# A change to a kernel

A Trainium2 kernel in raw Bass. Each change is traced through the code before it is run; then its result is given, and at the end why.

## The inputs

From the reference program:

~~~python
kernel_name = 'mk_flamingo_gated_d1_seqx_r4_4e9aef'
~~~

The reference program's inputs, by name, type and shape:

~~~text
x: float32 [8, 256, 256]
ctx_1024: float32 [8, 256, 256]
g_xattn: float32 [1]
g_ffn: float32 [1]
L0_xattn_Wq: float32 [256, 256]
L0_xattn_bq: float32 [256]
L0_xattn_Wk: float32 [256, 256]
L0_xattn_bk: float32 [256]
L0_xattn_Wv: float32 [256, 256]
L0_xattn_bv: float32 [256]
L0_xattn_Wo: float32 [256, 256]
L0_xattn_bo: float32 [256]
L0_ffn_cn_w1: float32 [256, 256]
L0_ffn_cn_b1: float32 [256]
L0_ffn_cn_w2: float32 [256, 128]
L0_ffn_cn_b2: float32 [128]
L0_ffn_cn_w3: float32 [128, 64]
L0_ffn_cn_b3: float32 [64]
L0_ffn_cn_w4: float32 [64, 1]
L0_ffn_cn_b4: float32 [1]
L0_ffn_gc_w1: float32 [256, 128]
L0_ffn_gc_b1: float32 [128]
L0_ffn_gc_w2: float32 [128, 64]
L0_ffn_gc_b2: float32 [64]
L0_ffn_gc_w3: float32 [64, 1]
L0_ffn_gc_b3: float32 [1]
L0_ffn_adaptive_range: float32 [1]
~~~

## The kernel

This version passes the check below. Parts that the changes do not touch are left out, as marked.

~~~python
import concourse.bass as bass
from concourse import mybir
from contextlib import ExitStack
FP32 = mybir.dt.float32
F32R = mybir.dt.float32r
ALU = mybir.AluOpType
ACT = mybir.ActivationFunctionType
AX = mybir.AxisListType
P = 128
B, S, D = 8, 256, 256
H = 16
DK = D // H
C = D // P
TC = S // P
HC = H // C
G = H // 4
SLOT = 32
# ... lines 18 to 23 stand in the diff
STEPS = B + len(STAGES) - 1
LOOP = (4, 8)
LOAD_LOOP = (2, 6)
class At:
    def __init__(self, base, turn=None):
        self.base, self.turn, self.u = base, turn, base % 2
    def n(self):
        return self.base if self.turn is None else self.turn * 2 + self.base
    def back(self, n):
# ... lines 33 to 39 left out
    def __init__(self, base, turn=None):
        self.base, self.turn = base, turn
# ... lines 42 to 54 left out
def build(nc, x, ctx_in, g_xattn, g_ffn, wq, bq, wk, bk, wv, bv, wo, bo,
          w1, b1, w2, b2, w3, b3, w4, b4, gw1, gb1, gw2, gb2, gw3, gb3, arange, out):
    with ExitStack() as stack:
        def sb(name, shape, dt=FP32):
            return stack.enter_context(nc.sbuf_tensor(name, shape, dt))
        def sem(name):
            return stack.enter_context(nc.semaphore(name))
        ident = sb("ident", [P, P])
        ones = sb("ones", [P, P])
        half_neg = sb("half_neg", [P, TC])
        eps = sb("eps", [P, TC])
        w_t = sb("w_t", [P, 4, C, D])
        w1_sb = sb("w1_sb", [P, C, D])
# ... lines 68 to 74 stand in the diff
        gw3_rep = sb("gw3_rep", [64, P])
# ... lines 76 to 82 stand in the diff
        gb1_sb = sb("gb1_sb", [P, 1])
        gb2_sb = sb("gb2_sb", [64, 1])
# ... lines 85 to 100 stand in the diff
        k_hi = sb("k_hi", [P, 2, C, S], F32R)
        k_lo = sb("k_lo", [P, 2, C, S], F32R)
        q_st = [sb(f"q_st{u}", [P, H, S], F32R) for u in range(2)]
        k_st = [sb(f"k_st{u}", [P, H, S], F32R) for u in range(2)]
        v_sl = sb("v_sl", [P, 2, TC, H, SLOT])
        neg_max = sb("neg_max", [P, C, HC, TC])
        max_parts = sb("max_parts", [P, C, 2, HC, TC], F32R)
# ... lines 108 to 140 stand in the diff
            k_ready k_hi_done k_lo_done q_ready q_hi_done q_lo_done v_ready v_done
            s1_ready s1_maxed max_hi_done max_parts_done max_tp_ready max_t_copied
# ... lines 143 to 149 stand in the diff
        stacked = [[sem(f"stacked{u}{c}") for c in range(C)] for u in range(2)]
        max_stored = [[sem(f"max_stored{u}{c}") for c in range(C)] for u in range(2)]
        weight_in = [sem(f"weight_in{i}") for i in range(4)]
        stored_u = [sem(f"stored{u}") for u in range(2)]
        (ident_done, half_neg_done, params_in, gates_in, small_in, bias_in, ones_stored, w_tp_ready, w_t_copied, tanh_done,
         prep_done, gates_ready, k0_zeroed, k1_zeroed, q0_zeroed, q1_zeroed, w4_zeroed, ones_done, v_zeroed, v_ones, aggr_done, rstd_added, rstd_done, xn_done,
         c_tp_ready, c_t_copied, x_tp_ready, x_t_copied,
         k_ready, k_hi_done, k_lo_done, q_ready, q_hi_done, q_lo_done, v_ready, v_done,
         s1_ready, s1_maxed, max_hi_done, max_parts_done, max_tp_ready, max_t_copied,
# ... lines 159 to 165 stand in the diff
            [("c_t", "A", c_t_copied, 1, 1), ("k", "A", k_lo_done, 2, 2), ("x_t", "A", x_t_copied, 1, 1),
             ("q", "A", q_lo_done, 2, 2), ("max0", "B", max_t_copied, 2, 1), ("v", "B", v_done, 1, 1)],
        ]
        def free_bank(pe, step, use):
# ... lines 170 to 172 left out
            for back in range(1, 2 * len(order) + 1):
                name, stage, signal, per, more = order[(i - back) % len(order)]
                ago = Step(step.base - (0 if back <= i else 1 if back <= i + len(order) else 2), step.turn)
                at = ago.batch(stage)
                if at is not None:
                    pe.wait_ge(signal, at.count(per, more))
                    break
# ... lines 180 to 185 stand in the diff
        def _(sp):
            def load(at):
                if at.turn is not None or at.base >= 2:
                    sp.wait_ge(xn_done, at.back(2).count(1, 1))
                    sp.wait_ge(c_tp_ready, at.back(2).count(1, 1))
# ... lines 191 to 195 left out
            def stack_parts(at, c):
                first = at.turn is None and at.base < 2
                heads = slice(c * HC, (c + 1) * HC)
                if c == 1:
                    if not first:
                        sp.wait_ge(st_ready, at.back(2).count(16, 16))
# ... lines 202 to 265 left out
        def _(pool):
# ... lines 267 to 304 left out
            def step(st):
                a, d = st.batch("A"), st.batch("D")
                if a:
                    pool.wait_ge(aggr_done, a.count(2, 2))
                    nc.gpsimd.tensor_tensor(var_eps[:, :], mean_var[:, :, 1], eps[:, :], ALU.add).then_inc(rstd_added, 1)
# ... lines 310 to 313 left out
                if d:
                    pool.wait_ge(gates_ready, 1)
                    if d.turn is not None or d.base >= 1:
                        pool.wait_ge(x2_done, d.count(1, 0))
# ... lines 318 to 324 stand in the diff
                    pool.wait_ge(rstd2_added, d.count(1, 1))
                    nc.gpsimd.tensor_tensor(rstd2[:, :], var_eps2[:, :], half_neg[:, :], ALU.pow).then_inc(rstd2_done, 1)
# ... lines 327 to 332 stand in the diff
            def transpose_weight(i, psum):
                w = W_ORDER[i]
                pe.wait_ge(weight_in[w], 16)
                for ci in range(C):
                    for co in range(C):
                        last = nc.tensor.transpose(psum[:, ci * D + co * P:ci * D + (co + 1) * P],
                                                   w_raw[:, w, co, ci * P:(ci + 1) * P], ident[:, :])
                last.then_inc(w_tp_ready, 1)
            for i in range(2):
                transpose_weight(i, misc[i])
            def transposes(psum, src, ready):
                for c in range(C):
                    for t in range(TC):
                        last = nc.tensor.transpose(psum[:, c * S + t * P:c * S + (t + 1) * P],
                                                   src[:, t, c * P:(c + 1) * P], ident[:, :])
                last.then_inc(ready, 1)
            def project(psum, w, src, ready):
                for co in range(C):
                    for ci in range(C):
                        last = nc.tensor.matmul(psum[:, co * S:(co + 1) * S], w_t[:, w, ci, co * P:(co + 1) * P],
# ... lines 353 to 382 left out
            def times_values(c, j):
# ... lines 384 to 389 left out
                for i in range(4):
                    last = nc.tensor.matmul(pv_bank[g % 2][SLOT * i:SLOT * (i + 1), 0:S],
                                            v_sl[:, c.u, t, 4 * g + i, :], probs[:, j % 2, i, :],
                                            start=(t == 0), stop=(t == TC - 1))
                last.then_inc(pv_done, 1)
            def transpose_max(st, at, c):
                pe.wait_ge(max_parts_done, at.count(2, c + 1))
                psum = free_bank(pe, st, f"max{c}")
                nc.tensor.transpose(psum[0:2 * HC * TC, 0:P],
                                    max_parts[:, c, :, :, :].bitcast(FP32).rearrange("p a h t -> p (a h t)"),
                                    ident[:, :]).then_inc(max_tp_ready, 1)
            def transpose_outputs(st, d, half):
                pe.wait_ge(o_t_copied, d.count(4, 2 * half + 2))
                psum = free_bank(pe, st, "o_a" if half == 0 else "o_b")
                for t in range(TC):
                    for i in range(2):
# ... lines 406 to 411 stand in the diff
                transposes(misc[1], c_in[:, 0, :, :], c_tp_ready)
                pe.wait_ge(xn_done, 1)
                transposes(query_bank(a), xn, x_tp_ready)
                pe.wait_ge(c_t_copied, 1)
                project(misc[1], 1, c_t[:, 0, :, :], k_ready)
# ... lines 417 to 422 left out
            def step(st):
# ... lines 424 to 427 left out
                for j in range(8):
# ... lines 429 to 460 left out
                    if j == 4 and d:
                        pe.wait_ge(o_nt_copied, d.count(1, 1))
                        psum = free_bank(pe, st, "y")
                        for t in range(TC):
                            for ci in range(C):
                                last = nc.tensor.matmul(psum[:, t * D:(t + 1) * D], o_nt[:, ci, t * P:(t + 1) * P],
                                                        w_t[:, 3, ci, :], start=(ci == 0), stop=(ci == C - 1))
                        last.then_inc(y_ready, 1)
                    if j == 5 and b:
                        transpose_max(st, b, 0)
                    if j == 6 and b:
                        pe.wait_ge(c_t_copied, b.count(1, 1))
                        psum = free_bank(pe, st, "v")
                        for t in range(TC):
                            for ci in range(C):
                                last = nc.tensor.matmul(psum[:, t * D:(t + 1) * D], c_t[:, b.u, ci, t * P:(t + 1) * P],
                                                        w_t[:, 2, ci, :], start=(ci == 0), stop=(ci == C - 1))
                        last.then_inc(v_ready, 1)
# ... lines 479 to 496 stand in the diff
                    pe.wait_ge(g2_done, n)
                for ci in range(C):
                    last = nc.tensor.matmul(l2_bank[:, :], w2_sb[:, ci, :], h1[n % 2][:, ci, :],
                                            start=(ci == 0), stop=(ci == C - 1))
                last.then_inc(l2_ready, 1)
            def layer3(n):
                pe.wait_ge(g2_done, n + 1)
                if n >= 1:
                    pe.wait_ge(g3_done, n)
                for half in range(2):
                    last = nc.tensor.matmul(l3_bank[64 * half:64 * (half + 1), 0:S], w3_sb[:, :],
                                            h2[n % 2][:, half * S:(half + 1) * S], start=True, stop=True)
                last.then_inc(l3_ready, 1)
            def layer4(n):
# ... lines 511 to 557 stand in the diff
                act.dma_start(w_raw[:, i, :, :], w.rearrange("(c p) i -> p c i", p=P)).then_inc(weight_in[i], 16)
            def copy_weight(i, psum):
                w = W_ORDER[i]
                act.wait_ge(w_tp_ready, i + 1)
                src = psum[:, :].rearrange("p (a n) -> p a n", a=2 * C)
                dst = w_t[:, w, :, :].rearrange("p a (c n) -> p (a c) n", c=C)
                if w < 2:
                    src = src.rearrange("p a (h r) -> p a h r", r=DK)
                    dst = dst.rearrange("p a (r h) -> p a h r", r=DK)
# ... lines 567 to 572 stand in the diff
                act.wait_ge(ready, at.count(1, 1))
                for c in range(C):
                    nc.scalar.activation(dst[:, at.u, c, :], psum[:, c * S:(c + 1) * S], ACT.Identity,
                                         bias=bqk[:, i, c:c + 1]).then_inc(done, 1)
            def copy_x_t(a):
                act.wait_ge(x_tp_ready, a.count(1, 1))
                nc.scalar.copy(x_t[:, :, :].rearrange("p c s -> p (c s)"), query_bank(a)[:, :]).then_inc(x_t_copied, 1)
            def copy_max(at, c, m):
                act.wait_ge(max_tp_ready, at.count(2, c + 1))
                if at.turn is not None or at.base >= 1:
                    last = at.back(1)
                    act.wait_ge(max_stored[last.u][c], last.count_of_parity(16))
                nc.scalar.copy(max_t[c][:, :], misc[m][0:2 * HC * TC, 0:P]).then_inc(max_t_copied, 1)
            def copy_outputs(at, g):
                act.wait_ge(pv_done, at.count(8, 2 * g + 2))
                nc.scalar.copy(o_t[:, at.u, g, :], pv_bank[g % 2][:, 0:S]).then_inc(o_t_copied, 1)
            def step(st):
                a, b, c, d = (st.batch(x) for x in STAGES)
                for j in range(8):
# ... lines 592 to 615 left out
                    if j == 3 and d:
                        act.wait_ge(o_nt_ready, d.count(1, 1))
                        nc.scalar.copy(o_nt[:, :, :].rearrange("p c s -> p (c s)"), misc[0][:, :]).then_inc(o_nt_copied, 1)
# ... lines 619 to 624 left out
                    if j == 7 and d:
                        act.wait_ge(x2_tp_ready, d.count(1, 1))
                        for ci in range(C):
# ... lines 628 to 633 stand in the diff
                if st.turn is None and st.base == 2:
                    act.wait_ge(gates_in, 16 * 6)
                    nc.scalar.activation(tanh_g[:, :], scal[:, 0:2], ACT.Tanh).then_inc(tanh_done, 1)
            run_steps(act, step)
            def gelu1(n):
                for co in range(C):
# ... lines 640 to 646 stand in the diff
                if n >= 2:
                    act.wait_ge(l3_ready, n - 1)
                nc.scalar.activation(h2[n % 2], l2_bank[:, :], ACT.Gelu, bias=b2_sb[:, :]).then_inc(g2_done, 1)
            def gelu3(n):
                act.wait_ge(l3_ready, n + 1)
                if n >= 2:
                    act.wait_ge(l4_ready, n - 1)
# ... lines 654 to 679 stand in the diff
            nc.vector.memset(k_st[1][64:P, :, :].bitcast(FP32), 0.0).then_inc(k1_zeroed, 1)
            def prepare_values():
                nc.vector.memset(v_sl[:, :, :, :, DK:SLOT].rearrange("p u t h e -> p (u t h) e"), 0.0).then_inc(v_zeroed, 1)
                dve.wait_ge(v_zeroed, 1)
# ... lines 684 to 700 stand in the diff
                    nc.vector.tensor_reduce(neg_max[:, j // 4, 2 * (j % 4):2 * (j % 4) + 2, t],
                                            s1_bank[t][:, :].rearrange("p (e s) -> p e s", e=2),
                                            AX.X, ALU.max, negate=True).then_inc(s1_maxed, 1)
            def split_max(at, c):
                dve.wait_ge(s1_maxed, at.count(16, 8 * (c + 1)))
# ... lines 706 to 711 left out
                nc.vector.tensor_tensor(lo, nm, hi.bitcast(FP32), ALU.subtract).then_inc(max_parts_done, 1)
            def project_lo(at, i, hi, lo, hi_done, done, psum):
                dve.wait_ge(hi_done, at.count(2, 2))
                for c in range(C):
                    nc.vector.scalar_tensor_tensor(lo[:, at.u, c, :], psum[:, c * S:(c + 1) * S], bqk[:, i, c:c + 1],
                                                   hi[:, at.u, c, :].bitcast(FP32), ALU.add, ALU.subtract).then_inc(done, 1)
            def norm_outputs(d, half):
                dve.wait_ge(o_tp_ready, d.count(2, half + 1))
                src = misc[0][:, :].rearrange("p (t h e) -> p t h e", t=TC, e=SLOT)
                rd = rden[:, :, :, :].rearrange("p t g i -> p t (g i)")
                nc.vector.reciprocal(rd, src[:, :, :, DK]).then_inc(rden_done, 1)
                dve.wait_ge(rden_done, d.count(2, half + 1))
                if half == 0 and (d.turn is not None or d.base >= 1):
                    dve.wait_ge(o_nt_ready, d.count(1, 0))
# ... lines 726 to 731 stand in the diff
                dve.drain()
                for t in range(TC):
                    nc.vector.bn_aggr(out_mean_var[:, t, :], out_stats[:, t, :]).then_inc(done, 1)
            def step(st):
                a, b, c, d = (st.batch(x) for x in STAGES)
                x_of = lambda t: x_in[:, bass.ds(a.n(), 1), t, :].rearrange("p b d -> p (b d)")
                x2_of = lambda t: x2[:, bass.ds(d.n(), 1), t, :].rearrange("p b d -> p (b d)")
                for j in range(8):
# ... lines 740 to 745 left out
                    if j == 1 and a:
# ... lines 747 to 752 left out
                        last.then_inc(xn_done, 1)
# ... lines 754 to 760 left out
                    if j == 5 and d:
                        dve.wait_ge(y_ready, d.count(1, 1))
                        dve.wait_ge(xb_done, d.count(2, 2))
                        nc.vector.scalar_tensor_tensor(x2[:, bass.ds(d.n(), 1), :, :].rearrange("p b t d -> p (b t d)"),
                                                       misc[0][:, :], tanh_g[:, 0:1], x_b[:, :, :].rearrange("p t d -> p (t d)"),
                                                       ALU.mult, ALU.add).then_inc(x2_done, 1)
                        dve.drain()
                        statistics(x2_of, stats2, mean_var2, aggr2_done)
                    if j == 6 and d:
                        dve.wait_ge(rstd2_done, d.count(1, 1))
                        for t in range(TC):
# ... lines 772 to 777 stand in the diff
                        norm_outputs(d, 0)
                    if j == 2 and d:
                        norm_outputs(d, 1)
                    if j == 6 and b:
                        dve.wait_ge(v_ready, b.count(1, 1))
                        if b.turn is None and b.base == 0:
                            dve.wait_ge(v_ones, 1)
# ... lines 785 to 790 stand in the diff
                    if st.base == 2:
                        prepare_gates()
                    if st.base == 3:
                        prepare_ffn()
            run_steps(dve, step)
# ... lines 796 to 823 stand in the diff
        'L0_ffn_cn_w4', 'L0_ffn_cn_b4', 'L0_ffn_gc_w1', 'L0_ffn_gc_b1', 'L0_ffn_gc_w2', 'L0_ffn_gc_b2',
# ... lines 825 to 840 left out
~~~

## The check

Each version is built for the chip and then run in the instruction-level simulator with its race detector on. The run must end, and the outputs must be finite and agree with the reference within bounds. A version can fail by a data race, a semaphore race, a deadlock, NaN or inf, wrong values, a read of memory that it has not written, or a refusal by the build. The simulator fills memory that was never written with NaN and refuses most reads of bytes that still belong to an earlier tile.

## Change 1, to the kernel above

~~~diff
--- before.py
+++ after.py
@@ -18,6 +18,7 @@
 PARTS = 4 * DK
 CYCLES = 3
 PAIRS = B // 2
+TP = 2 * TC
 N2 = 2 * S
 EPS = 1e-5
 STAGES = "ABCD"
@@ -68,7 +69,8 @@
         w2_sb = sb("w2_sb", [P, C, P])
         w3_sb = sb("w3_sb", [P, 64])
         w4_col = sb("w4_col", [P, 2])
-        w4_rep = sb("w4_rep", [P, 2, P])
+        uv_hi = sb("uv_hi", [P, C, 2 * D], F32R)
+        uv_lo = sb("uv_lo", [P, C, 2 * D], F32R)
         gw1_sb = sb("gw1_sb", [P, C, P])
         gw2_sb = sb("gw2_sb", [P, 64])
         gw3_col = sb("gw3_col", [64, 1])
@@ -76,7 +78,6 @@
         bqk = sb("bqk", [P, 2, C])
         bv_bc = sb("bv_bc", [P, D])
         bo_bc = sb("bo_bc", [P, D])
-        thbo = sb("thbo", [P, D])
         b1_sb = sb("b1_sb", [P, C])
         b2_sb = sb("b2_sb", [P, 1])
         b3_sb = sb("b3_sb", [P, 1])
@@ -85,16 +86,18 @@
         scal = sb("scal", [P, 5])
         tanh_g = sb("tanh_g", [P, 2])
         half_b = sb("half_b", [P, 2])
-        sign = sb("sign", [P, 1])
+        sign = sb("sign", [P, 2])
         gain = sb("gain", [P, 3])
         x_in = sb("x_in", [P, B, TC, D])
-        c_in = sb("c_in", [P, 2, TC, D])
+        front = sb("front", [P, 4 * TC * D])
+        c_in, xn, x_t = front[:, 0:2 * TC * D], front[:, 2 * TC * D:3 * TC * D], front[:, 3 * TC * D:4 * TC * D]
+        c_in = c_in.rearrange("p (u t d) -> p u t d", u=2, t=TC)
+        xn = xn.rearrange("p (t d) -> p t d", t=TC)
+        x_t = x_t.rearrange("p (c s) -> p c s", c=C)
         stats = sb("stats", [P, TC, 6])
         mean_var = sb("mean_var", [P, TC, 2])
         var_eps = sb("var_eps", [P, TC])
         rstd = sb("rstd", [P, TC])
-        xn = sb("xn", [P, TC, D])
-        x_t = sb("x_t", [P, C, S])
         c_t = sb("c_t", [P, 2, C, S])
         q_hi = sb("q_hi", [P, 2, C, S], F32R)
         q_lo = sb("q_lo", [P, 2, C, S], F32R)
@@ -108,33 +111,50 @@
         max_t = [sb(f"max_t{c}", [2 * HC * TC, P], F32R) for c in range(C)]
         probs = sb("probs", [P, 2, 4, S])
         o_t = sb("o_t", [P, 2, G, S])
+        back = sb("back", [P, 4 * TC * D])
+        o_n, x_b, x2n = (back[:, i * TC * D:(i + 1) * TC * D].rearrange("p (t d) -> p t d", t=TC) for i in range(3))
+        o_nt = back[:, 3 * TC * D:4 * TC * D].rearrange("p (c s) -> p c s", c=C)
         rden = sb("rden", [P, TC, 2, 4])
-        o_n = sb("o_n", [P, TC, D])
-        o_nt = sb("o_nt", [P, C, S])
-        x_b = sb("x_b", [P, TC, D])
         stats2 = sb("stats2", [P, TC, 6])
         mean_var2 = sb("mean_var2", [P, TC, 2])
         var_eps2 = sb("var_eps2", [P, TC])
         rstd2 = sb("rstd2", [P, TC])
-        x2n = sb("x2n", [P, TC, D])
         x2 = sb("x2", [P, B, TC, D])
         w_raw = x2[:, 0:4, :, :]
+        mean_all = sb("mean_all", [P, B, TC])
+        rstd_all = sb("rstd_all", [P, B, TC])
         state = sb("state", [P, C, B, S])
+        uv_more = sb("uv_more", [P, TP, 2 * D])
         sums = sb("sums", [P, C, B])
-        h1 = [x_in[:, 2 * u:2 * u + 2, :, :].rearrange("p c t d -> p c (t d)") for u in range(2)]
-        twist = [x_in[:, 4 + 2 * u:6 + 2 * u, :, :].rearrange("p c t d -> p c (t d)") for u in range(2)]
-        h2 = [v_sl[:, 0, u, :, :].rearrange("p h e -> p (h e)") for u in range(2)]
-        tz = [v_sl[:, 1, u, :, :].rearrange("p h e -> p (h e)") for u in range(2)]
-        coup = [probs[:, 0, 2 * u:2 * u + 2, :].rearrange("p a s -> p (a s)") for u in range(2)]
+        h1 = [v_sl[:, u, :, :, :].rearrange("p t h e -> p t (h e)") for u in range(2)]
+        h2 = [probs[:, 0, 2 * u:2 * u + 2, :].rearrange("p a s -> p (a s)") for u in range(2)]
         h3 = [probs[:, 1, u, :] for u in range(2)]
-        fin = [o_t[:, 0, 2 * u:2 * u + 2, :] for u in range(2)]
+        mixed = [w_t[:, 2 * u:2 * u + 2, :, :].rearrange("p a c d -> p (a c) d") for u in range(2)]
+        mixed += [back[:, u * TP * D:(u + 1) * TP * D].rearrange("p (k d) -> p k d", k=TP) for u in range(2)]
+        xr = [o_t[:, u, 0:2, :] for u in range(2)]
+        tw = [o_t[:, u, 2:4, :] for u in range(2)]
+        fin = [c_t[:, u, :, :] for u in range(2)]
+        uv = [x_in[:, 0:4, :, :].rearrange("p b t d -> p b (t d)"), front[:, :].rearrange("p (k n) -> p k n", k=TP), uv_more[:, :, :],
+              x_in[:, 4:8, :, :].rearrange("p b t d -> p b (t d)")]
+        x_parts = [[t[:, c, :, :].rearrange("p u s -> p (u s)") for c in range(C)] for t in (q_hi, q_lo, k_hi, k_lo)]
+        x_hi, x_lo = x_parts[0::2], x_parts[1::2]
+        tz = sb("tz", [P, CYCLES * PAIRS, 2, TC])
+        coup = sb("coup", [P, CYCLES * PAIRS, 2, TC])
+        minus_c1 = sb("minus_c1", [P, PAIRS, 2, TC])
+        alpha2 = sb("alpha2", [P, PAIRS, 2, TC])
+        beta2 = sb("beta2", [P, PAIRS, 2, TC])
+        g_alpha2 = sb("g_alpha2", [P, PAIRS, 2, TC])
+        g_beta2 = sb("g_beta2", [P, PAIRS, 2, TC])
+        prod = sb("prod", [P, PAIRS, 4, 2, TC])
+        g_alpha3 = sb("g_alpha3", [P, PAIRS, 2, TC])
+        g_beta3 = sb("g_beta3", [P, PAIRS, 2, TC])
         gh1 = sb("gh1", [P, B])
         gh2 = sb("gh2", [64, B])
         gz = sb("gz", [P, B])
         base_c = sb("base_c", [P, B])
         bank = [stack.enter_context(nc.psum_tensor(f"bank{i}", [P, 512], FP32)) for i in range(8)]
         st_bank, s1_bank, pv_bank, misc = bank[0:2], bank[2:4], bank[4:6], bank[6:8]
-        l1_bank, l2_bank, l3_bank, l4_bank = [bank[0:2], bank[2:4]], bank[4], bank[5], bank[6]
+        l1_bank, uv_bank, l2_bank, l3_bank, l4_bank, gl_bank = bank[0:2], bank[2:4], bank[4], bank[5], bank[6], bank[7]
         names = """ident_done half_neg_done params_in gates_in small_in bias_in ones_stored w_tp_ready w_t_copied tanh_done
             prep_done gates_ready k0_zeroed k1_zeroed q0_zeroed q1_zeroed w4_zeroed ones_done v_zeroed v_ones aggr_done rstd_added rstd_done xn_done
             c_tp_ready c_t_copied x_tp_ready x_t_copied
@@ -143,7 +163,7 @@
             st_ready exp_done pv_done o_t_copied o_tp_ready rden_done o_normed o_nt_ready o_nt_copied
             xb_done y_ready x2_done aggr2_done rstd2_added rstd2_done x2n_done x2_tp_ready state_ready
             l1_ready g1_done l2_ready g2_done l3_ready g3_done l4_ready tanh_z_done coup_done
-            twist_done moved_done gl_ready gl_done base_done fin_tp_ready fin_done""".split()
+            x_hi_done x_parts_done uv_ready uv_done mixed_done xr_done tw_done gl_ready gl_done base_done fin_half fin_done stats_kept""".split()
         sem_of = {n: sem(n) for n in names}
         x_loaded = [sem(f"x_loaded{u}") for u in range(2)]
         c_loaded = [sem(f"c_loaded{u}") for u in range(2)]
@@ -159,7 +179,8 @@
          st_ready, exp_done, pv_done, o_t_copied, o_tp_ready, rden_done, o_normed, o_nt_ready, o_nt_copied,
          xb_done, y_ready, x2_done, aggr2_done, rstd2_added, rstd2_done, x2n_done, x2_tp_ready,
          state_ready, l1_ready, g1_done, l2_ready, g2_done, l3_ready, g3_done, l4_ready, tanh_z_done, coup_done,
-         twist_done, moved_done, gl_ready, gl_done, base_done, fin_tp_ready, fin_done) = [sem_of[n] for n in names]
+         x_hi_done, x_parts_done, uv_ready, uv_done, mixed_done, xr_done, tw_done, gl_ready, gl_done, base_done, fin_half,
+         fin_done, stats_kept) = [sem_of[n] for n in names]
         USES = [
             [("max1", "C", max_t_copied, 2, 2), ("o_a", "D", o_normed, 2, 1), ("o_b", "D", o_normed, 2, 2),
              ("o_nt", "D", o_nt_copied, 1, 1), ("y", "D", x2_done, 1, 1), ("x2_t", "D", state_ready, 2, 2)],
@@ -180,6 +201,11 @@
             return misc[m]
         def query_bank(a):
             return misc[0] if a.turn is None and a.base == 0 else misc[1]
+        def uv_work(st, j):
+            if st.turn is not None or st.base < B + 1:
+                return None
+            pair, part = divmod((st.base - B - 1) * 8 + j, TP + 1)
+            return (pair, part - 1 if part else None)
         W_ORDER = (1, 0, 2, 3)
         block = stack.enter_context(nc.Block())
         @block.sync
@@ -318,7 +344,7 @@
                     b = bass.ds(d.n(), 1)
                     for t in range(TC):
                         ins = nc.gpsimd.tensor_tensor(x_b[:, t, :], x_in[:, b, t, :].rearrange("p b d -> p (b d)"),
-                                                      thbo[:, :], ALU.add)
+                                                      bo_bc[:, :], ALU.add)
                         ins.then_inc(xb_done, 1)
                     pool.wait_ge(aggr2_done, d.count(2, 2))
                     nc.gpsimd.tensor_tensor(var_eps2[:, :], mean_var2[:, :, 1], eps[:, :], ALU.add).then_inc(rstd2_added, 1)
@@ -327,6 +353,21 @@
                 if st.turn is None and st.base < 3:
                     (zero_rest, load_gates, load_ffn)[st.base]()
             run_steps(pool, step)
+            Q = D // 4
+            pool.wait_ge(o_tp_ready, 2 * B)
+            pool.wait_ge(stats_kept, B)
+            for b in range(B):
+                if b >= 2:
+                    pool.wait_ge(fin_done, b - 1)
+                for t in range(TC):
+                    last = nc.gpsimd.tensor_scalar(xr[b % 2][:, t, :], x2[:, b, t, :], mean_all[:, b, t:t + 1],
+                                                   rstd_all[:, b, t:t + 1], ALU.subtract, ALU.mult)
+                last.then_inc(xr_done, 1)
+                pool.wait_ge(xr_done, b + 1)
+                for to, of, factor in ((0, 2, 1.0), (1, 3, -1.0), (2, 0, -1.0), (3, 1, 1.0)):
+                    last = nc.gpsimd.tensor_scalar(tw[b % 2][:, :, to * Q:(to + 1) * Q], xr[b % 2][:, :, of * Q:(of + 1) * Q],
+                                                   factor, None, ALU.mult)
+                last.then_inc(tw_done, 1)
         @block.tensor
         def _(pe):
             pe.wait_ge(ident_done, 2)
@@ -406,6 +447,21 @@
                         last = nc.tensor.transpose(psum[:, (2 * t + i) * P:(2 * t + i + 1) * P],
                                                    o_t[:, d.u, 2 * half + i, t * P:(t + 1) * P], ident[:, :])
                 last.then_inc(o_tp_ready, 1)
+            def products(p, k):
+                n = TP * p + k
+                if n == 0:
+                    pe.wait_ge(s1_maxed, 16 * B)
+                if k == 0:
+                    pe.wait_ge(x_parts_done, 2 * (p + 1))
+                if n >= 2:
+                    pe.wait_ge(uv_done, n - 1)
+                i = 0
+                for x_part, w_part in ((x_hi, uv_hi), (x_hi, uv_lo), (x_lo, uv_hi)):
+                    for ci in range(C):
+                        last = nc.tensor.matmul(uv_bank[n % 2][:, :], x_part[p % 2][ci][:, k * P:(k + 1) * P],
+                                                w_part[:, ci, :], start=(i == 0), stop=(i == 3 * C - 1))
+                        i += 1
+                last.then_inc(uv_ready, 1)
             def first_projections(a):
                 pe.wait_ge(c_loaded[0], 16)
                 pe.wait_ge(w_t_copied, 2)
@@ -479,18 +535,25 @@
                     if j == 7 and d:
                         pe.wait_ge(x2n_done, d.count(1, 1))
                         transposes(free_bank(pe, st, "x2_t"), x2n, x2_tp_ready)
+                    work = uv_work(st, j)
+                    if work and work[1] is not None:
+                        products(*work)
             run_steps(pe, step)
-            def layer1(n, co):
+            def layer1(n):
                 p = n % PAIRS
-                if n >= PAIRS:
-                    pe.wait_ge(moved_done, 2 * (n - PAIRS) + 2)
-                if n >= 2:
-                    pe.wait_ge(g1_done, 2 * (n - 2) + co + 1)
-                for ci in range(C):
-                    last = nc.tensor.matmul(l1_bank[n % 2][co][:, :], w1_sb[:, ci, co * P:(co + 1) * P],
-                                            state[:, ci, 2 * p:2 * p + 2, :].rearrange("p b s -> p (b s)"),
-                                            start=(ci == 0), stop=(ci == C - 1))
-                last.then_inc(l1_ready, 1)
+                if n < PAIRS:
+                    pe.wait_ge(uv_done, TP * (p + 1))
+                    src = uv[p]
+                else:
+                    pe.wait_ge(mixed_done, n - PAIRS + 1)
+                    src = mixed[p]
+                if n >= 1:
+                    pe.wait_ge(g1_done, 2 * n)
+                for co in range(C):
+                    for k in range(TP):
+                        last = nc.tensor.transpose(l1_bank[co][:, k * P:(k + 1) * P], src[:, k, co * P:(co + 1) * P],
+                                                   ident[:, :])
+                    last.then_inc(l1_ready, 1)
             def layer2(n):
                 pe.wait_ge(g1_done, 2 * n + 2)
                 if n >= 1:
@@ -511,47 +574,34 @@
                 pe.wait_ge(g3_done, n + 1)
                 if n >= 1:
                     pe.wait_ge(tanh_z_done, n)
-                for half in range(2):
-                    last = nc.tensor.matmul(l4_bank[:, half * S:(half + 1) * S], w4_rep[:, half, :], h3[n % 2],
+                for t in range(TC):
+                    last = nc.tensor.matmul(l4_bank[:, 2 * t:2 * t + 2], h3[n % 2][:, t * P:(t + 1) * P], w4_col[:, :],
                                             start=True, stop=True)
                 last.then_inc(l4_ready, 1)
-            def ffn_step(n):
-                if n < CYCLES * PAIRS:
-                    layer1(n, 0)
-                if 0 <= n - 2:
-                    layer3(n - 2)
-                if n < CYCLES * PAIRS:
-                    layer1(n, 1)
-                if 0 <= n - 2:
-                    layer4(n - 2)
-                if 0 <= n - 1 < CYCLES * PAIRS:
-                    layer2(n - 1)
+            last_pair = PAIRS - 1
             pe.wait_ge(state_ready, 2 * B)
-            ffn_step(0)
-            pe.wait_ge(params_in, 16 * 5)
             for ci in range(C):
-                last = nc.tensor.matmul(l4_bank[:, 0:B], gw1_sb[:, ci, :], sums[:, ci, :],
+                last = nc.tensor.matmul(gl_bank[:, 0:B], gw1_sb[:, ci, :], sums[:, ci, :],
                                         start=(ci == 0), stop=(ci == C - 1))
             last.then_inc(gl_ready, 1)
+            layer1(0)
+            products(last_pair, 0)
             pe.wait_ge(gl_done, 1)
-            nc.tensor.matmul(l4_bank[0:64, 64:64 + B], gw2_sb[:, :], gh1[:, :], start=True, stop=True).then_inc(gl_ready, 1)
-            ffn_step(1)
+            nc.tensor.matmul(gl_bank[0:64, 64:64 + B], gw2_sb[:, :], gh1[:, :], start=True, stop=True).then_inc(gl_ready, 1)
+            products(last_pair, 1)
             pe.wait_ge(gl_done, 2)
-            nc.tensor.matmul(l4_bank[:, 128:128 + B], gw3_rep[:, :], gh2[:, :], start=True, stop=True).then_inc(gl_ready, 1)
-            pe.wait_ge(gl_done, 3)
+            nc.tensor.matmul(gl_bank[:, 128:128 + B], gw3_rep[:, :], gh2[:, :], start=True, stop=True).then_inc(gl_ready, 1)
+            layer1(1)
+            layer2(0)
+            products(last_pair, 2)
+            products(last_pair, 3)
             for n in range(2, CYCLES * PAIRS + 2):
-                ffn_step(n)
-            for b in range(B):
-                pe.wait_ge(moved_done, 2 * ((CYCLES - 1) * PAIRS + b // 2) + 2)
-                if b >= 2:
-                    pe.wait_ge(fin_done, b - 1)
-                else:
-                    pe.wait_ge(g1_done, 2 * CYCLES * PAIRS)
-                for t in range(TC):
-                    for ci in range(C):
-                        last = nc.tensor.transpose(l1_bank[b % 2][0][:, t * D + ci * P:t * D + (ci + 1) * P],
-                                                   state[:, ci, b, t * P:(t + 1) * P], ident[:, :])
-                last.then_inc(fin_tp_ready, 1)
+                if n < CYCLES * PAIRS:
+                    layer1(n)
+                layer3(n - 2)
+                if n - 1 < CYCLES * PAIRS:
+                    layer2(n - 1)
+                layer4(n - 2)
         @block.scalar
         def _(act):
             for i, w in ((1, wk), (0, wq)):
@@ -567,6 +617,21 @@
                 nc.scalar.copy(dst, src).then_inc(w_t_copied, 1)
             for i in range(2):
                 copy_weight(i, misc[i])
+            def split_hi(p):
+                if p < 2:
+                    for c in range(C):
+                        act.wait_ge(stacked[0][c], 16 * 9 * (B // 2))
+                        act.wait_ge(stacked[1][c], 16 * 9 * (B // 2))
+                else:
+                    act.wait_ge(uv_ready, TP * (p - 1))
+                for ci in range(C):
+                    nc.scalar.copy(x_hi[p % 2][ci], state[:, ci, 2 * p:2 * p + 2, :].rearrange("p b s -> p (b s)")
+                                   ).then_inc(x_hi_done, 1)
+            def copy_uv(p, k):
+                act.wait_ge(uv_ready, TP * p + k + 1)
+                if p == 3:
+                    act.wait_ge(xb_done, 2 * B)
+                nc.scalar.copy(uv[p][:, k, :], uv_bank[k % 2][:, :]).then_inc(uv_done, 1)
             def project_hi(at, i, dst, ready, done, psum):
                 if at.turn is None and at.base == 0 and i == 1:
                     act.wait_ge(bias_in, 16 * 5)
@@ -628,6 +693,9 @@
                             nc.scalar.activation(state[:, ci, bass.ds(d.n(), 1), :].rearrange("p b s -> p (b s)"),
                                                  misc[0][:, ci * S:(ci + 1) * S], ACT.Identity,
                                                  accum_out=sums[:, ci, bass.ds(d.n(), 1)]).then_inc(state_ready, 1)
+                    work = uv_work(st, j)
+                    if work:
+                        (split_hi(work[0]) if work[1] is None else copy_uv(*work))
                 if st.turn is None and st.base == 0:
                     for i in range(2, 4):
                         copy_weight(i, misc[0])
@@ -640,7 +708,7 @@
                     act.wait_ge(l1_ready, 2 * n + co + 1)
                     if co == 0 and n >= 2:
                         act.wait_ge(l2_ready, n - 1)
-                    nc.scalar.activation(h1[n % 2][:, co, :], l1_bank[n % 2][co][:, :], ACT.Gelu,
+                    nc.scalar.activation(h1[n % 2][:, co, :], l1_bank[co][:, :], ACT.Gelu,
                                          bias=b1_sb[:, co:co + 1]).then_inc(g1_done, 1)
             def gelu2(n):
                 act.wait_ge(l2_ready, n + 1)
@@ -654,26 +722,30 @@
                 nc.scalar.activation(h3[n % 2], l3_bank[:, 0:S], ACT.Gelu, bias=b3_sb[:, :]).then_inc(g3_done, 1)
             def tanh_z(n):
                 act.wait_ge(l4_ready, n + 1)
-                if n >= 2:
-                    act.wait_ge(coup_done, 2 * (n - 1))
-                nc.scalar.activation(tz[n % 2], l4_bank[:, :], ACT.Tanh, bias=half_b[:, 0:1], scale=0.5).then_inc(tanh_z_done, 1)
+                nc.scalar.activation(tz[:, n, :, :].rearrange("p h t -> p t h"),
+                                     l4_bank[:, 0:2 * TC].rearrange("p (t h) -> p t h", h=2), ACT.Tanh,
+                                     bias=half_b[:, 0:1], scale=0.5).then_inc(tanh_z_done, 1)
             act.wait_ge(prep_done, 1)
             act.wait_ge(gl_ready, 1)
-            nc.scalar.activation(gh1[:, :], l4_bank[:, 0:B], ACT.Gelu, bias=gb1_sb[:, :], scale=1.0 / S).then_inc(gl_done, 1)
+            nc.scalar.activation(gh1[:, :], gl_bank[:, 0:B], ACT.Gelu, bias=gb1_sb[:, :], scale=1.0 / S).then_inc(gl_done, 1)
+            copy_uv(PAIRS - 1, 0)
+            act.wait_ge(gl_ready, 2)
+            nc.scalar.activation(gh2[:, :], gl_bank[0:64, 64:64 + B], ACT.Gelu, bias=gb2_sb[:, :]).then_inc(gl_done, 1)
             gelu1(0)
-            act.wait_ge(gl_ready, 2)
-            nc.scalar.activation(gh2[:, :], l4_bank[0:64, 64:64 + B], ACT.Gelu, bias=gb2_sb[:, :]).then_inc(gl_done, 1)
+            copy_uv(PAIRS - 1, 1)
+            act.wait_ge(gl_ready, 3)
+            nc.scalar.activation(gz[:, :], gl_bank[:, 128:128 + B], ACT.Tanh, bias=half_b[:, 1:2], scale=0.5).then_inc(gl_done, 1)
             gelu1(1)
             gelu2(0)
-            act.wait_ge(gl_ready, 3)
-            nc.scalar.activation(gz[:, :], l4_bank[:, 128:128 + B], ACT.Tanh, bias=half_b[:, 1:2], scale=0.5).then_inc(gl_done, 1)
+            for k in range(2, TP):
+                copy_uv(PAIRS - 1, k)
             for n in range(2, CYCLES * PAIRS + 2):
-                gelu3(n - 2)
                 if n < CYCLES * PAIRS:
                     gelu1(n)
-                tanh_z(n - 2)
+                gelu3(n - 2)
                 if n - 1 < CYCLES * PAIRS:
                     gelu2(n - 1)
+                tanh_z(n - 2)
         @block.vector
         def _(dve):
             nc.vector.memset(ones[:, :], 1.0).then_inc(ones_done, 1)
@@ -684,17 +756,28 @@
                 nc.vector.memset(v_sl[:, :, :, :, DK:DK + 1].rearrange("p u t h e -> p (u t h) e"), 1.0).then_inc(v_ones, 1)
             def prepare_gates():
                 dve.wait_ge(tanh_done, 1)
-                nc.vector.tensor_scalar(thbo[:, :], bo_bc[:, :], tanh_g[:, 0:1], None, ALU.mult).then_inc(gates_ready, 1)
+                nc.vector.tensor_scalar(bo_bc[:, :], bo_bc[:, :], tanh_g[:, 0:1], None, ALU.mult).then_inc(gates_ready, 1)
             def prepare_ffn():
                 dve.wait_ge(small_in, 16 * 10)
-                for half in range(2):
-                    nc.vector.tensor_scalar(w4_rep[:, half, :], ones[:, :], w4_col[:, half:half + 1], None, ALU.mult)
                 nc.vector.tensor_scalar(gw3_rep[:, :], ones[0:64, :], gw3_col[:, :], None, ALU.mult)
                 nc.vector.tensor_scalar(half_b[:, :], scal[:, 3:5], 0.5, None, ALU.mult)
                 nc.vector.tensor_scalar(gain[:, 0:1], scal[:, 2:3], 0.3, None, ALU.mult)
                 nc.vector.tensor_scalar(gain[:, 1:2], scal[:, 2:3], 0.7, None, ALU.mult)
-                nc.vector.memset(sign[0:64, :], 1.0)
-                nc.vector.memset(sign[64:P, :], -1.0).then_inc(prep_done, 1)
+                nc.vector.memset(sign[0:64, 0:1], 1.0)
+                nc.vector.memset(sign[64:P, 0:1], -1.0)
+                nc.vector.memset(sign[0:64, 1:2], -1.0)
+                nc.vector.memset(sign[64:P, 1:2], 1.0)
+                dve.drain()
+                dve.wait_ge(params_in, 16 * 5)
+                pieces = [(slice(0, D), ci, ones, ci) for ci in range(C)]
+                pieces += [(slice(D, 2 * D), ci, sign[:, 1 - ci:2 - ci], 1 - ci) for ci in range(C)]
+                for cols, ci, factor, src in pieces:
+                    nc.vector.tensor_scalar(uv_hi[:, ci, cols], w1_sb[:, src, :], factor[:, 0:1], None, ALU.mult)
+                dve.drain()
+                for cols, ci, factor, src in pieces:
+                    last = nc.vector.scalar_tensor_tensor(uv_lo[:, ci, cols], w1_sb[:, src, :], factor[:, 0:1],
+                                                          uv_hi[:, ci, cols].bitcast(FP32), ALU.mult, ALU.subtract)
+                last.then_inc(prep_done, 1)
             def max_of(b, j):
                 for t in range(TC):
                     dve.wait_ge(s1_ready, b.count(16, 2 * j + t + 1))
@@ -726,6 +809,11 @@
                 nc.vector.tensor_tensor(o_n[:, :, half * P:(half + 1) * P].rearrange("p t (h e) -> p t h e", e=DK),
                                         src[:, :, :, 0:DK], rd.unsqueeze(3).to_broadcast([P, TC, HC, DK]),
                                         ALU.mult).then_inc(o_normed, 1)
+            def split_lo(p):
+                for ci in range(C):
+                    dve.wait_ge(x_hi_done, 2 * p + ci + 1)
+                    nc.vector.tensor_tensor(x_lo[p % 2][ci], state[:, ci, 2 * p:2 * p + 2, :].rearrange("p b s -> p (b s)"),
+                                            x_hi[p % 2][ci].bitcast(FP32), ALU.subtract).then_inc(x_parts_done, 1)
             def statistics(src, out_stats, out_mean_var, done):
                 for t in range(TC):
                     nc.vector.bn_stats(out_stats[:, t, :], src(t))
@@ -772,6 +860,9 @@
                             last = nc.vector.tensor_scalar(x2n[:, t, :], x2_of(t), mean_var2[:, t, 0:1], rstd2[:, t:t + 1],
                                                            ALU.subtract, ALU.mult)
                         last.then_inc(x2n_done, 1)
+                        b_of = bass.ds(d.n(), 1)
+                        nc.vector.tensor_copy(mean_all[:, b_of, :].rearrange("p b t -> p (b t)"), mean_var2[:, :, 0])
+                        nc.vector.tensor_copy(rstd_all[:, b_of, :].rearrange("p b t -> p (b t)"), rstd2[:, :]).then_inc(stats_kept, 1)
                     if b:
                         max_of(b, j)
                     if j == 1 and d:
@@ -785,6 +876,9 @@
                         nc.vector.tensor_tensor(v_sl[:, b.u, :, :, 0:DK], misc[1][:, :].rearrange("p (t h e) -> p t h e", t=TC, e=DK),
                                                 bv_bc[:, :].rearrange("p (h e) -> p h e", e=DK).unsqueeze(1).to_broadcast([P, TC, H, DK]),
                                                 ALU.add).then_inc(v_done, 1)
+                    work = uv_work(st, j)
+                    if work and work[1] is None:
+                        split_lo(work[0])
                 if st.turn is None:
                     if st.base == 0:
                         prepare_values()
@@ -796,28 +890,61 @@
             dve.wait_ge(gl_done, 3)
             nc.vector.tensor_scalar(base_c[:, :], gz[:, :], gain[:, 1:2], 0.1, ALU.mult, ALU.add).then_inc(base_done, 1)
             dve.wait_ge(base_done, 1)
-            for n in range(CYCLES * PAIRS):
-                p = n % PAIRS
-                dve.wait_ge(tanh_z_done, n + 1)
-                for half in range(2):
-                    nc.vector.tensor_scalar(coup[n % 2][:, half * S:(half + 1) * S], tz[n % 2][:, half * S:(half + 1) * S],
-                                            gain[:, 0:1], base_c[:, 2 * p + half:2 * p + half + 1],
-                                            ALU.mult, ALU.add).then_inc(coup_done, 1)
-                dve.wait_ge(coup_done, 2 * n + 2)
-                half_state = [state[:, ci, 2 * p:2 * p + 2, :].rearrange("p b s -> p (b s)") for ci in range(C)]
-                for ci in range(C):
-                    nc.vector.scalar_tensor_tensor(twist[n % 2][:, ci, :], half_state[1 - ci], sign[:, :], coup[n % 2],
-                                                   ALU.mult, ALU.mult).then_inc(twist_done, 1)
-                for ci in range(C):
-                    dve.wait_ge(twist_done, 2 * n + 2)
-                    nc.vector.tensor_tensor(half_state[ci], half_state[ci], twist[n % 2][:, ci, :],
-                                            ALU.add if ci == 0 else ALU.subtract).then_inc(moved_done, 1)
-            for b in range(B):
-                dve.wait_ge(fin_tp_ready, b + 1)
+            def tt(dst, x, y, op):
+                return nc.vector.tensor_tensor(dst, x, y, op)
+            def finish_batch(p, half):
+                b = 2 * p + half
+                dve.wait_ge(tw_done, b + 1)
                 if b >= 2:
                     dve.wait_ge(stored_u[b % 2], 16 * (b // 2))
-                nc.vector.scalar_tensor_tensor(fin[b % 2].rearrange("p t d -> p (t d)"), l1_bank[b % 2][0][:, :], tanh_g[:, 1:2],
-                                               x2[:, b, :, :].rearrange("p t d -> p (t d)"), ALU.mult, ALU.add).then_inc(fin_done, 1)
+                for t in range(TC):
+                    nc.vector.scalar_tensor_tensor(fin[b % 2][:, t, :], xr[b % 2][:, t, :], g_alpha3[:, p, half, t:t + 1],
+                                                   x2[:, b, t, :], ALU.mult, ALU.add).then_inc(fin_half, 1)
+                for t in range(TC):
+                    dve.wait_ge(fin_half, TC * b + t + 1)
+                    last = nc.vector.scalar_tensor_tensor(fin[b % 2][:, t, :], tw[b % 2][:, t, :], g_beta3[:, p, half, t:t + 1],
+                                                          fin[b % 2][:, t, :], ALU.mult, ALU.add)
+                last.then_inc(fin_done, 1)
+            u_of = lambda p, k: uv[p][:, k, 0:D]
+            v_of = lambda p, k: uv[p][:, k, D:2 * D]
+            column = lambda x, k: x[:, k // TC, k % TC:k % TC + 1]
+            def turn_v(p):
+                for k in range(TP):
+                    nc.vector.scalar_tensor_tensor(v_of(p, k), u_of(p, k), column(minus_c1[:, p, :, :], k), v_of(p, k),
+                                                   ALU.mult, ALU.add)
+            for n in range(CYCLES * PAIRS):
+                cycle, p = divmod(n, PAIRS)
+                c, c1 = coup[:, n, :, :], coup[:, p, :, :]
+                dve.wait_ge(tanh_z_done, n + 1)
+                nc.vector.scalar_tensor_tensor(c, tz[:, n, :, :], gain[:, 0:1],
+                                               base_c[:, 2 * p:2 * p + 2].unsqueeze(2).to_broadcast([P, 2, TC]), ALU.mult, ALU.add)
+                dve.drain()
+                if cycle < CYCLES - 1:
+                    for k in range(TP):
+                        last = nc.vector.scalar_tensor_tensor(mixed[p][:, k, :], v_of(p, k), column(c, k),
+                                                              u_of(p, k) if cycle == 0 else mixed[p][:, k, :], ALU.mult, ALU.add)
+                    last.then_inc(mixed_done, 1)
+                if cycle == 0:
+                    nc.vector.tensor_scalar(minus_c1[:, p, :, :], c1, -1.0, None, ALU.mult)
+                    dve.drain()
+                    turn_v(p)
+                if cycle == 1:
+                    tt(prod[:, p, 0, :, :], c, c1, ALU.mult)
+                    tt(beta2[:, p, :, :], c, c1, ALU.add)
+                    dve.drain()
+                    nc.vector.tensor_scalar(alpha2[:, p, :, :], prod[:, p, 0, :, :], -1.0, 1.0, ALU.mult, ALU.add)
+                    dve.drain()
+                    nc.vector.tensor_scalar(g_alpha2[:, p, :, :], alpha2[:, p, :, :], tanh_g[:, 1:2], None, ALU.mult)
+                    nc.vector.tensor_scalar(g_beta2[:, p, :, :], beta2[:, p, :, :], tanh_g[:, 1:2], None, ALU.mult)
+                if cycle == 2:
+                    tt(prod[:, p, 1, :, :], c, g_beta2[:, p, :, :], ALU.mult)
+                    tt(prod[:, p, 2, :, :], c, g_alpha2[:, p, :, :], ALU.mult)
+                    dve.drain()
+                    tt(g_alpha3[:, p, :, :], g_alpha2[:, p, :, :], prod[:, p, 1, :, :], ALU.subtract)
+                    tt(g_beta3[:, p, :, :], g_beta2[:, p, :, :], prod[:, p, 2, :, :], ALU.add)
+                    dve.drain()
+                    for half in range(2):
+                        finish_batch(p, half)
 _INS = ['x', 'ctx_1024', 'g_xattn', 'g_ffn', 'L0_xattn_Wq', 'L0_xattn_bq', 'L0_xattn_Wk', 'L0_xattn_bk',
         'L0_xattn_Wv', 'L0_xattn_bv', 'L0_xattn_Wo', 'L0_xattn_bo',
         'L0_ffn_cn_w1', 'L0_ffn_cn_b1', 'L0_ffn_cn_w2', 'L0_ffn_cn_b2', 'L0_ffn_cn_w3', 'L0_ffn_cn_b3',
~~~

### Trace

1. The diff, in order.
 - Constants: `TP = 4`.
 - SBUF: `w4_rep` and `thbo` go. `uv_hi`/`uv_lo`, `uv_more`, `mean_all`/`rstd_all` and small coefficient tensors come. `front` holds c_in, xn, x_t; `back` holds o_n, x_b, x2n, o_nt. New aliases lie over v_sl, probs, w_t, o_t, c_t, x_in and q/k hi/lo.
 - PSUM: l1 = banks 0-1, uv = 2-3, l2 = 4, l3 = 5, l4 = 6, gl = 7.
 - Semaphores: x_hi_done, x_parts_done, uv_ready, uv_done, mixed_done, xr_done, tw_done, fin_half and stats_kept come.
 - `uv_work` schedules pair work in steps 9 and 10.
 - Pool: x_b uses bo_bc; a tail builds xr and tw.
 - PE: `products`, transposing `layer1`, a small layer4, a new tail order.
 - ACT: `split_hi`, `copy_uv`, small tanh_z, a new tail order.
 - DVE: in-place bo_bc, signed weights, `split_lo`, kept statistics, coefficient algebra, `finish_batch`.

2. Space, in bytes per partition. Large tensors: ident+ones 1024, w_t 8192, w1/w2/w3 3328, uv_hi+uv_lo 8192, gw1/gw2/gw3_rep 1792, bv/bo 2048, x_in 16384, front 8192, c_t 4096, q/k hi/lo 16384, q_st+k_st 65536, v_sl 8192, probs 8192, o_t 8192, back 8192, x2 16384, state 16384, uv_more 8192. The sum is 208896. Small tensors add 3164, giving 212060. The Trainium skill's SBUF page puts usable space at about 208 KiB, 212992. Rounding each small tensor to 32 bytes adds about 516 and still fits, narrowly.

3. Schedule. `uv_work` index is (base-9)*8+j. Index 0 is split of pair 0, 1-4 its products, 5 split of pair 1, 6-9 products, 10 split of pair 2, 11-14 products, 15 split of pair 3. Index 15 is step 10, j = 7. Pair 3's products run in the tail.

4. Deadlock in the tail? ACT needs gl_ready 1, which PE gives first. ACT's `copy_uv(3, 0)` needs uv_ready 13; PE reaches `products(3,0)`, which needs uv_done 11 (12 are posted) and x_parts_done 8. Next, `products(3,1)` needs uv_done 12. `layer1(1)` waits g1_done 2, from `gelu1(0)`, which needs only l1_ready 2. `products(3,3)` waits uv_done 14, posted by `copy_uv(3,1)`. Middle trip n=4: layer1(4) waits mixed_done 1, which needs tanh_z(0), issued by ACT in trip 2. Last layer1, n=11: mixed_done 8, equal to the eight increments of cycles 0 and 1. Every wait is reachable.

5. Overwritten operands. x_hi/x_lo lie on q/k hi/lo; `split_hi` waits both `stacked` families for p<2 and uv_ready 4*(p-1) after. uv[0] is x_in 0:4, whose last D use is step 6, ordered through xb_done and x2_done. uv[3] is guarded by `act.wait_ge(xb_done, 2 * B)`. uv[1] is front, whose last PE reads feed the batch-7 projections that ACT has consumed. xr and tw sit on o_t, behind `pool.wait_ge(o_tp_ready, 2 * B)`. mixed[2:4] on back is written only after state_ready 16 has led to tanh_z.

6. PSUM. Banks 2-3: `pe.wait_ge(s1_maxed, 16 * B)`, reached in step 8. Banks 0-1: PE already waited for the exponentials to feed its pv products. Bank 6 is behind state_ready 16. Four transposes share a bank, but none accumulates. No conflict found.

7. Removed wait `params_in` on PE: is gw1 still ordered? `prepare_ffn` now has `dve.wait_ge(params_in, 16 * 5)`, and PE meets DVE later through x_parts_done. The wait has moved, not vanished. bo_bc scaled in place has x_b as its only printed later reader, behind gates_ready.

8. Algebra. Let J give (sign·s1, -sign·s0), so J² = -1. The V weights: rows ci=0 take `sign[:, 1:2]` times w1 block 1, which is -sign; rows ci=1 take sign times block 0. This is W1 applied to Js. Cycle 0 mixes U+c1V; turn_v gives V-c1U; cycle 1 adds c2 times that. alpha2 = 1-c1c2, beta2 = c1+c2, alpha3 = alpha2-c3·beta2, beta3 = beta2+c3·alpha2: all right. The quarter moves (0,2,1), (1,3,-1), (2,0,-1), (3,1,1) equal J. `column(c, k)` maps k to half k//2 and t k%2, as the pair's token blocks do.

9. DVE same-engine reads. `uv_lo` reads uv_hi after a drain; minus_c1, alpha2, prod and g_alpha3 are each drained before use; fin waits on fin_half. The v_of values written by `turn_v` are read a cycle later with several drains between. Pool waits xr_done before reading xr. Each of these pairs has its fence.

10. ACT same-engine reads. `split_hi` reads `state[:, ci, 2*p:2*p+2, :]`, which ACT itself writes. For p=0 the batches 0 and 1 come from steps 3 and 4; later free_bank waits on state_ready, then ACT waits on PE, so a chain orders them. p=1 (batches 2, 3) and p=2 (batches 4, 5, last written in step 8) close alike.

11. p=3 at step 10, j=7 reads batches 6 and 7. Batch 7 is written in that same j: `nc.scalar.activation(state[:, ci, ...]).then_inc(state_ready, 1)` for ci 0 and 1, and the next lines are `work = uv_work(st, j)` and `split_hi(3)`. Its only wait is `act.wait_ge(uv_ready, TP * (p - 1))`, the value 8. That was posted by products(1,3) at index 9, step 10 j=1, and says nothing about batch 7. No wait for state_ready 16 and no drain stands between. For ci=0 one activation intervenes, for ci=1 the copy of ci=0; neither is a semaphore.

12. Does FIFO issue close it? The Trainium skill's VectorE page warns that same-engine read-after-write needs a semaphore and says AWS's compiler treats it so; its stale ScalarE measurement is an accumulator read as the next scale. One intervening operation cured the DVE cases measured, so silicon values might be right here. The check concerns declared order, though, and the surrounding code fences such pairs throughout. The bytes state[:, :, 7, :] remain unordered between write and read.

13. Weighing: liveness, values and space come out sound, the last with little margin. The unfenced read of batch 7's state in `split_hi(3)` is present on every schedule. The forecast is a data race reported on ACT there; the doubt is whether the detector accepts same-queue order on this engine.

Verdict before the run: it fails with a data race (chance of passing: 40 in 100).

### Result

The version failed with a data race.

~~~text
RaceCondition: Single-core race (core 0)
READ(state) without proper synchronization with prior op WRITE(state) which is Activation instruction #272, but this READ is only synchronized with Activation instructions through #269.
Prior Instruction I-3020 : ACT Activation wait:S[x2_tp_ready]>=8 out=[dt.float32@state_set+1792:[[4096, 128], [1, 256]], dt.float32@sums_set+7:[[16, 128], [1, 1]]] in=[dt.float32@bank6_set:[[512, 128], [1, 256]], 0, 1, 0] func=ActivationFunctionType.Identity  update:S[state_ready]++1
Current Instruction I-3023 : ACT TensorCopy wait:S[uv_ready]>=8 out=[dt.float32r@k_hi_set:[[1024, 128], [1, 512]]] in=[dt.float32@state_set+1536:[[4096, 128], [1, 512]]]  update:S[x_hi_done]++1
~~~

## Trying a fix

Step 11 found it: #272 is batch 7's ci=0 write of state, raising state_ready. The TensorCopy is split_hi(3), reading from +1536, batches 6 and 7, behind only uv_ready>=8. A count of 4 * (p + 1) on state_ready covers each pair's four increments.

~~~diff
--- before.py
+++ after.py
@@ -619,4 +619,5 @@
                 copy_weight(i, misc[i])
             def split_hi(p):
+                act.wait_ge(state_ready, 4 * (p + 1))
                 if p < 2:
                     for c in range(C):
~~~

For p = 3 the wait asks for 16, and both activations of batch 7 stand before it in the same j, so it is reachable and orders both halves. Pairs 0 to 2 ask for 4, 8 and 12, already issued earlier. split_lo inherits the order through x_hi_done. No space is added. The risk left is a second fault in the rewritten tail, which rests partly on lines left out and which the first error would have hidden. Chance of passing: 75 in 100.

The patched version passed the check.

The run confirms that this wait closes the race and that no second fault stood behind it; the patched version was not run on a chip. The patch cures the fault. `split_hi(3)` now waits for the completion of both batch-7 activations on its own engine, and that overlap is all it gives up. For pairs 0 to 2 the counts belong to earlier steps. The change stays whole.

## Why change 1 failed

The rule comes from the message: queue order on ACT does not order a read after a write. The printed lines of the passing kernel had no ACT reader of `state`; PE read it behind `pe.wait_ge(state_ready, 2 * B)`.

Chip harm is unclear. The Trainium skill measures stale same-engine reads on VectorE, and on ScalarE for an accumulator used as the next scale. One intervening VectorE op removed the hazard, and here one ACT op lies between each write and its read.

The trace in hindsight. The forecast was right. Step 11 decided it, and the message's offsets in `state` confirm its batches. The space total in step 2 recounts to 208896 + 3164 = 212060, and the tail waits 11, 12, 14 and 8 in step 4 recount too. Step 6 (exponentials before the pv products) and part of step 10 (the `free_bank` chain) rest on left-out lines. The doubt in step 13, whether the detector accepts same-queue order on ACT, is settled for this pair: it does not.

To carry over. When a change adds a reader on the same engine that produces the data, check at the tightest loop trip that some wait or drain covers the last write to the bytes read, since a wait on another signal may date from before it.
